# A change to a kernel

A Trainium2 kernel in raw Bass. Each change is traced through the code before it is run; then its result is given, and at the end why.

## The kernel

This version passes the check below. Parts that the changes do not touch are left out, as marked.

~~~python
import concourse.bass as bass
from concourse import mybir
from contextlib import ExitStack
P = 128
TPG = 4
GROUP = TPG * P
PIECE = 512
SLOTS = 4
TOPK = 32
PREFIX = 64
NGATHER = TOPK
COMMON = 14
CUTS = [16, 17, 18, 19, 20, 21, 23, 26, NGATHER]
ROUNDS = TOPK // 8
NAT = 4
LN_EPS = 1e-5
fp32 = mybir.dt.float32
u32 = mybir.dt.uint32
i32 = mybir.dt.int32
ALU = mybir.AluOpType
ACT = mybir.ActivationFunctionType
AX = mybir.AxisListType
RMAX = bass.bass_isa.ReduceOp.max
class Steps:
    def __init__(self, engine, semaphore, carrier):
        self.engine, self.semaphore, self.carrier = engine, semaphore, carrier
        self.base, self.turn, self.per, self.k = 0, None, 0, 0
    def value(self, k):
        return self.base + k if self.turn is None else self.turn * self.per + (self.base + k)
    def mark(self, instruction):
        instruction.then_inc(self.semaphore, 1)
        self.k += 1
        return self.k
    def settle(self, k=None, tell=None):
        self.engine.wait_ge(self.semaphore, self.value(self.k if k is None else k))
        if tell is not None:
            self.engine.sem_inc(tell, 1)
        elif self.turn is not None:
            self.engine.sem_inc(self.carrier, 1)
    def link(self, instruction, tell=None):
        self.mark(instruction)
        self.settle(tell=tell)
    def enter(self, turn, per):
        self.base, self.turn, self.per, self.k = self.base + self.k, turn, per, 0
    def leave(self, turns):
        assert self.k == self.per, (self.k, self.per)
        self.base, self.turn, self.k = self.base + turns * self.per, None, 0
def build(nc, x, adj, alpha, w0, b0, w1, w2, b2, w3, b3, out):
    N = x.shape[0]
    NT = N // P
    NG = NT // TPG
    NPC = N // PIECE
    BPP = PIECE // P
    NP = NT // 2
    K4 = NPC // SLOTS
    assert NG % 2 == 0 and NPC % SLOTS == 0
    x_v = x.rearrange("(t p) f -> p t f", p=P)
    out_v = out.rearrange("(t p) f -> p t f", p=P)
    adj_v = adj.rearrange("(g r p) (c x) -> g c p r x", p=P, r=TPG, x=PIECE)
    adj_rows = adj.rearrange("(t p) n -> t p n", p=P)
    table = nc.dram_tensor("h_table", (N + PREFIX, P), fp32).ap()
    turned = nc.dram_tensor("adj_turned", (NG, NP, P, 2 * GROUP), fp32).ap()
    turned_v = turned.rearrange("g (c k) p x -> g c p k x", k=2)
    ctx = ExitStack()
    with ctx:
        def sb(name, shape, dt=fp32):
            return ctx.enter_context(nc.sbuf_tensor(name, shape, dt))
        def pb(name, shape):
            return ctx.enter_context(nc.psum_tensor(name, shape, fp32))
        def sem(name):
            return ctx.enter_context(nc.semaphore(name))
        X = sb("X", [P, NT, P])
        H = sb("H", [P, NT, P])
        AGG = sb("AGG", [P, NT, P])
        D = sb("D", [P, max(N, 2 * NGATHER * P)])
        PIECES = sb("PIECES", [P, max(SLOTS * TPG * PIECE, N)])
        ATS = sb("ATS", [P, NAT, 2 * GROUP])
        AT = [ATS[:, i, :] for i in range(NAT)]
        aggT = sb("aggT", [P, GROUP])
        gmax = sb("gmax", [P, P])
        ident = sb("ident", [P, P])
        wnat = sb("wnat", [P, 2, P])
        W = [sb(f"W{i}", [P, P]) for i in range(4)]
        bias = sb("bias", [P, 3, P])
        alph = sb("alph", [P, 2])
        IDX = sb("IDX", [P, NT + 2, NGATHER], mybir.dt.uint16)
        idx_now = [sb(f"idx_now{i}", [P, NGATHER], u32) for i in range(2)]
        rs_part = sb("rs_part", [P, TPG, NPC])
        RS = sb("RS", [P, NT])
        DEN = sb("DEN", [P, NT])
        FLAGS = sb("FLAGS", [P, 2, NT])
        FLAGR = sb("FLAGR", [P, 2, NT])
        CTL = sb("CTL", [1, 3, NT], i32)
        ctlf = sb("ctlf", [1, 2, NT])
        sm = sb("sm", [P, 14, NT])
        dots = sb("dots", [P, NT])
        ones_col = sb("ones_col", [P, 1])
        s4 = sb("s4", [P, 10, TPG])
        f8 = sb("f8", [P, 8])
        fidx = sb("fidx", [P, TOPK], u32)
        pfx = sb("pfx", [P, 2, PREFIX])
        pfxn = sb("pfxn", [PREFIX, P])
        pieces = [PIECES[:, i * TPG * PIECE:(i + 1) * TPG * PIECE].rearrange("p (r x) -> p r x", r=TPG)
                  for i in range(SLOTS)]
        SQ = D[:, 0:N].rearrange("p (t f) -> p t f", f=P)
        pieces_t = [PIECES[:, i * TPG * PIECE:(i + 1) * TPG * PIECE].rearrange("p (b x) -> p b x", b=BPP)
                    for i in range(SLOTS)]
        ring = [D[:, i * NGATHER * P:(i + 1) * NGATHER * P].rearrange("p (k f) -> p k f", f=P) for i in range(2)]
        dacc = ATS[:, 0:2, :].rearrange("p k (b x) -> p (k b) x", b=2)
        CW = NPC * 8
        at = [0]
        def part(n):
            at[0] += n
            assert at[0] <= D.shape[1]
            return D[:, at[0] - n:at[0]]
        cand = part(TPG * CW).rearrange("p (r c e) -> p r c e", r=TPG, e=8)
        cidx = part(TPG * CW).bitcast(u32).rearrange("p (r c e) -> p r c e", r=TPG, e=8)
        cbase = part(TPG * CW).rearrange("p (r c e) -> p r c e", r=TPG, e=8)
        pos = part(TPG * CW).rearrange("p (r c e) -> p r c e", r=TPG, e=8)
# ... lines 120 to 122 left out
        ones = part(PREFIX)
        top = part(TPG * TOPK).rearrange("p (r k) -> p r k", r=TPG)
        topm = part(TPG * TOPK).rearrange("p (r k) -> p r k", r=TPG)
        topd = part(TPG * TOPK).rearrange("p (r k) -> p r k", r=TPG)
        psT = [pb(f"psT{i}", [P, 2 * GROUP]) for i in range(2)]
        psA = pb("psA", [P, GROUP])
        psN = pb("psN", [P, GROUP])
        psX = pb("psX", [P, GROUP])
        psY = pb("psY", [P, GROUP])
        junk = [psX, psY]
        s_load = sem("s_load")
        s_ident = sem("s_ident")
        ident_ready = sem("ident_ready")
        pick_constants = sem("pick_constants")
        prefix_copied = sem("prefix_copied")
        weights_transposed = sem("weights_transposed")
        carrier = {e: sem(f"carrier_{e}") for e in ("dve", "act", "pe", "sp", "pool")}
        dve_step = sem("dve_step")
        pick_step = sem("pick_step")
        act_step = sem("act_step")
        piece_loaded = [sem(f"piece_loaded{i}") for i in range(SLOTS)]
        pass_ready = sem("pass_ready")
        pair_transposed = [sem("pair_transposed")]
        piece_scanned = [sem(f"piece_scanned{q}") for q in range(3)]
# ... lines 147 to 150 left out
        nat_ready = sem("nat_ready")
        nat_copied = sem("nat_copied")
# ... lines 153 to 170 left out
        piece_multiplied = [sem(f"piece_multiplied{q}") for q in (1, 2)]
# ... lines 172 to 175 left out
        prefix_t = sem("prefix_t")
        prefix_scanned = sem("prefix_scanned")
        prefix_n = sem("prefix_n")
        prefix_ready = sem("prefix_ready")
        table_stored = sem("table_stored")
        idx_staged = sem("idx_staged")
        gathered = [sem(f"gathered{i}") for i in range(2)]
        reduced = sem("reduced")
        gather_step = sem("gather_step")
        x_done = sem("x_done")
        s_out = sem("s_out")
        block = ctx.enter_context(nc.Block())
        LOADS = 9 * 16
        PICK = 22 + 2 * ROUNDS * TPG
        SCAN = [2 * TPG, TPG, TPG]
        FULL = 16 * NGATHER
        def tiles_of(A, g):
            return A[:, bass.ds(g * TPG, TPG)]
        @block.sync
        def _(sp):
            sp.dma_start(X[:, :, :], x_v).then_inc(s_load, 16)
            sp.dma_start(wnat[:, 0, :], w0).then_inc(s_load, 16)
            sp.dma_start(wnat[:, 1, :], w2).then_inc(s_load, 16)
            sp.dma_start(W[1][:, :], w1).then_inc(s_load, 16)
            sp.dma_start(W[3][:, :], w3).then_inc(s_load, 16)
            for n, b in enumerate((b0, b2, b3)):
                sp.dma_start(bias[:, n, :], b.partition_broadcast(P)).then_inc(s_load, 16)
            sp.dma_start(alph[:, 0:1], alpha.partition_broadcast(P)).then_inc(s_load, 16)
            def load_pieces(q):
                with sp.Fori(0, NG) as g:
                    for c in range(NPC):
                        sp.wait_ge(pair_transposed[q], g * (2 * NPC) + 2 * (c + 1))
                        sp.sem_inc(carrier["sp"], 1)
                        sp.wait_ge(piece_scanned[q], g * (NPC * SCAN[q]) + SCAN[q] * (c + 1))
                        if q == 0:
                            sp.sem_inc(carrier["sp"], 1)
                            sp.wait_ge(piece_summed, g * NPC + (c + 1))
                        sp.sem_inc(carrier["sp"], 1)
                        sp.dma_start(pieces[c % SLOTS], adj_v[bass.ds(g, 1), c, :, :, :])\
                          .then_inc(piece_loaded[c % SLOTS], 16)
            def load_turned(q):
                with sp.Fori(0, NG) as g:
                    for c in range(NPC):
                        sp.wait_ge(piece_multiplied[q - 1], g * NPC + (c + 1))
                        sp.sem_inc(carrier["sp"], 1)
                        sp.wait_ge(piece_scanned[q], g * (NPC * SCAN[q]) + SCAN[q] * (c + 1))
                        sp.sem_inc(carrier["sp"], 1)
                        sp.dma_start(PIECES[:, (c % SLOTS) * TPG * PIECE:(c % SLOTS + 1) * TPG * PIECE]
                                     .rearrange("p (k x) -> p k x", k=2), turned_v[bass.ds(g, 1), c, :, :, :])\
                          .then_inc(piece_loaded[c % SLOTS], 16)
            load_pieces(0)
            sp.wait_ge(ctl_ready, 1)
            any_general = sp.value_load(CTL[0:1, 2, 0:1], min_val=0, max_val=1)
            with sp.If(any_general > 0):
                with sp.Fori(0, NT) as t:
                    general = sp.value_load(CTL[0:1, 1, bass.ds(t, 1)], min_val=0, max_val=1)
                    sp.wait_ge(row_used, t + 1)
                    sp.sem_inc(carrier["sp"], 1)
                    with sp.If(general > 0):
                        sp.dma_start(PIECES[:, 0:N], adj_rows[bass.ds(t, 1), :, :]).then_inc(row_loaded, 16)
                    with sp.Else():
                        sp.dma_start(PIECES[0:16, 0:8], adj_rows[0, 0:16, 0:8]).then_inc(row_loaded, 16)
            sp.wait_ge(turned_stored, 1)
            load_turned(1)
            sp.wait_ge(h_ready, 1)
            sp.dma_start(table[0:N, :].rearrange("(t p) f -> p t f", p=P), AGG[:, :, :]).then_inc(table_stored, 16)
            sp.wait_ge(prefix_ready, 1)
            sp.dma_start(table[N:N + PREFIX, :], pfxn[:, :]).then_inc(table_stored, 16)
            load_turned(2)
            sp.wait_ge(x_done, 1)
            sp.dma_start(out_v, X[:, :, :]).then_inc(s_out, 16)
            sp.wait_ge(s_out, 16)
            sp.wait_ge(table_stored, 32)
        @block.gpsimd
        def _(pool):
            pool.memset(ident[:, :], 0.0).then_inc(s_ident, 1)
            pool.wait_ge(s_ident, 1)
            pool.affine_select(out=ident[:, :], in_=ident[:, :], compare_op=ALU.not_equal, fill=1.0,
                               base=0, pattern=[[-1, P]], channel_multiplier=1).then_inc(ident_ready, 1)
            pool.memset(IDX[:, NT:NT + 2, :], 0).then_inc(ident_ready, 1)
            pool.wait_ge(pass_ready, 1)
            pool.memset(ones, 1.0).then_inc(pick_constants, 1)
            pool.iota(cbase, [[0, TPG], [PIECE, NPC], [0, 8]], base=1, channel_multiplier=0,
                      allow_small_or_imprecise_dtypes=True).then_inc(pick_constants, 1)
            pool.sem_inc(pair_free, NAT)
            with pool.Fori(0, NG) as g:
                def landed(k):
                    pool.wait_ge(pair_stored[k % NAT], g * (16 * (NP // NAT)) + 16 * (k // NAT + 1))
                    pool.sem_inc(pair_free, 1)
                for k in range(NP):
                    pool.wait_ge(pair_copied, g * NP + (k + 1 + 2))
                    pool.sem_inc(carrier["pool"], 1)
                    pool.dma_start(turned[bass.ds(g, 1), k, :, :], AT[k % NAT]).then_inc(pair_stored[k % NAT], 16)
                    if k >= 2:
                        landed(k - 2)
                landed(NP - 2)
                landed(NP - 1)
            pool.sem_inc(turned_stored, 1)
            pool.wait_ge(flags_ready, 1)
            pool.partition_all_reduce(FLAGR[:, :, :].rearrange("p a t -> p (a t)"),
                                      FLAGS[:, :, :].rearrange("p a t -> p (a t)"), P, RMAX)\
                .then_inc(flags_reduced, 1)
            def gather(par, k, inc):
                pool.indirect_dma_start(ring[par][:, k, :], None, table,
                                        bass.IndirectOffsetOnAxis(ap=idx_now[par][:, k:k + 1], axis=0))\
                    .then_inc(gathered[par], inc)
            def gathers(par, n, cuts):
                def leaf(count):
                    for k in range(COMMON, count):
                        share = (NGATHER - COMMON) * (k + 1 - COMMON) // (count - COMMON) - \
                            (NGATHER - COMMON) * (k - COMMON) // (count - COMMON)
                        gather(par, k, 16 * share)
                if len(cuts) == 1:
                    leaf(cuts[0])
                    return
                with pool.If(n < cuts[0] + 1):
                    leaf(cuts[0])
                with pool.Else():
                    gathers(par, n, cuts[1:])
            pool.wait_ge(ctl_ready, 1)
            pool.wait_ge(table_stored, 32)
            with pool.Fori(0, NT // 2) as i:
                for par in range(2):
                    n = pool.value_load(CTL[0:1, 0, bass.ds(i * 2 + par, 1)], min_val=1, max_val=NGATHER)
                    pool.wait_ge(idx_staged, i * 2 + (par + 1))
                    pool.sem_inc(carrier["pool"], 1)
                    for k in range(COMMON):
                        gather(par, k, 16)
                    gathers(par, n, CUTS)
        @block.tensor
        def _(pe):
# ... lines 307 to 310 left out
            def project(n, w):
                with pe.Fori(0, NG // 2) as i:
                    for h in range(2):
                        pe.wait_ge(staged, i * 2 + (n * NG + h + 1))
                        for r in range(TPG):
                            last = nc.tensor.transpose(psT[h][:, r * P:(r + 1) * P],
                                                       AT[h][:, r * P:(r + 1) * P], ident[:, :])
                        last.then_inc(stage_read, 1)
                    for h, ps in enumerate((psX, psY)):
                        pe.wait_ge(hT_copied, i * 2 + (n * NG + h + 1))
                        pe.wait_ge(proj_out, i * 2 + (n * NG + h + 1))
                        for r in range(TPG):
                            last = nc.tensor.matmul(ps[:, r * P:(r + 1) * P],
                                                    AT[h][:, GROUP + r * P:GROUP + (r + 1) * P], W[w][:, :],
                                                    start=True, stop=True)
                        last.then_inc(projected, 1)
            def turn_back(g, q):
                pe.wait_ge(acc_copied, g + (q * NG + 2))
                pe.wait_ge(nat_copied, g + (q * NG + 1))
                for r in range(TPG):
                    last = nc.tensor.transpose(psN[:, r * P:(r + 1) * P], aggT[:, r * P:(r + 1) * P], ident[:, :])
                last.then_inc(nat_ready, 1)
            def turned_pass(q):
                pe.wait_ge(pass_ready, q + 1)
                with pe.Fori(0, NG) as g:
                    for c in range(NPC):
                        pe.wait_ge(piece_loaded[c % SLOTS], g * (16 * K4) + 16 * (q * NG * K4 + c // SLOTS + 1))
                        if c == 0:
                            pe.wait_ge(acc_copied, g + (q * NG + 1))
                        for b in range(BPP):
                            j = BPP * c + b
                            last = nc.tensor.matmul(psA[:, :], H[:, j, :], pieces_t[c % SLOTS][:, b, :],
                                                    start=(j == 0), stop=(j == NT - 1))
                        last.then_inc(piece_multiplied[q - 1], 1)
                    turn_back(g, q)
                    pe.wait_ge(dots_summed, g + ((q - 1) * NG + 1))
                    pe.wait_ge(den_step, g + ((q - 1) * NG + 1))
                    for r in range(TPG):
                        last = nc.tensor.matmul(psX[:, r:r + 1], dacc[:, 0, r * P:(r + 1) * P], ones_col[:, :],
                                                start=True, stop=True)
                    last.then_inc(den_ready, 1)
            def adjacency_pass(q):
                pe.wait_ge(pass_ready, q + 1)
                with pe.Fori(0, NG) as g:
                    def turn_pair(k):
                        if k % 2 == 0:
                            c = k // 2
                            pe.wait_ge(piece_loaded[c % SLOTS], g * (16 * K4) + 16 * (q * NG * K4 + c // SLOTS + 1))
                        pe.wait_ge(pair_copied, g * NP + (q * NG * NP + k + 1))
                        for b in range(2):
                            x0 = (k % 2) * 2 * P + b * P
                            for r in range(TPG):
                                last = nc.tensor.transpose(psT[k % 2][:, b * GROUP + r * P:b * GROUP + (r + 1) * P],
                                                           pieces[(k // 2) % SLOTS][:, r, x0:x0 + P], ident[:, :])
                        last.then_inc(pair_transposed[q], 1)
                    turn_pair(0)
                    for k in range(NP):
                        if k + 1 < NP:
                            turn_pair(k + 1)
                        pe.wait_ge(pair_copied, g * NP + (q * NG * NP + k + 1 + 2))
                        if k == 0:
                            pe.wait_ge(acc_copied, g + (q * NG + 1))
                        for b in range(2):
                            j = 2 * k + b
                            last = nc.tensor.matmul(psA[:, :], H[:, j, :], AT[k % NAT][:, b * GROUP:(b + 1) * GROUP],
                                                    start=(j == 0), stop=(j == NT - 1))
                        last.then_inc(pair_used, 1)
                    turn_back(g, q)
            pe.sem_inc(pair_transposed[0], 2 * SLOTS)
            pe.sem_inc(pair_used, NAT)
            pe.sem_inc(piece_multiplied[0], SLOTS)
            pe.sem_inc(stage_read, 2)
            pe.sem_inc(nat_ready, 1)
            pe.sem_inc(projected, 2)
            project(0, 0)
            adjacency_pass(0)
            project(1, 1)
            turned_pass(1)
            pe.sem_inc(piece_multiplied[1], SLOTS)
            project(2, 2)
            pe.wait_ge(h_ready, 1)
            nc.tensor.transpose(psX[:, 0:PREFIX], AGG[0:PREFIX, 0, :], ident[0:PREFIX, 0:PREFIX]).then_inc(prefix_t, 1)
            pe.wait_ge(prefix_scanned, 1)
            nc.tensor.transpose(psY[0:PREFIX, 0:P], pfx[:, 1, :], ident[:, :]).then_inc(prefix_n, 1)
            turned_pass(2)
            project(3, 3)
        @block.scalar
        def _(act):
            st = Steps(act, act_step, carrier["act"])
            asked = [0]
            def job(out, in_, func, **kw):
                asked[0] += 1
                act.wait_ge(for_act, asked[0])
                nc.scalar.activation(out, in_, func, **kw).then_inc(from_act, 1)
            def project(n, dest):
                with act.Fori(0, NG // 2) as i:
                    for h in range(2):
                        act.wait_ge(stage_read, i * 2 + (n * NG + h + 1 + 2))
                        act.wait_ge(projected, i * 2 + (n * NG + h + 1))
                        act.sem_inc(carrier["act"], 1)
                        nc.scalar.activation(AT[h][:, GROUP:2 * GROUP], psT[h][:, 0:GROUP], ACT.Copy)\
                            .then_inc(hT_copied, 1)
                    for h, ps in enumerate((psX, psY)):
                        act.wait_ge(projected, i * 2 + (n * NG + h + 1 + 2))
                        act.sem_inc(carrier["act"], 1)
                        nc.scalar.activation(tiles_of(dest, i * 2 + h), ps[:, :], ACT.Copy).then_inc(proj_out, 1)
            def adjacency_pass(q):
                with act.Fori(0, NG) as g:
                    if q == 0:
                        st.enter(g, TPG * NPC)
                    for k in range(NP):
                        act.wait_ge(pair_transposed[q], g * NP + (k + 1 + 2 * SLOTS))
                        act.wait_ge(pair_used, g * NP + (k + 1))
                        act.wait_ge(pair_free, g * NP + (k + 1))
                        nc.scalar.activation(AT[k % NAT], psT[k % 2][:, :], ACT.Copy).then_inc(pair_copied, 1)
                        if q == 0 and k % 2 == 1:
                            c = k // 2
                            if c == 0:
                                act.wait_ge(rs_reduced, g + 1)
                                act.sem_inc(carrier["act"], 1)
                            act.wait_ge(piece_loaded[c % SLOTS], g * (16 * K4) + 16 * (c // SLOTS + 1))
                            act.sem_inc(carrier["act"], 1)
                            for r in range(TPG):
# ... lines 434 to 442 left out
            def copy_sums(g, q):
                act.wait_ge(nat_ready, g + (q * NG + 1))
                act.sem_inc(carrier["act"], 1)
                nc.scalar.activation(aggT[:, :], psA[:, :], ACT.Copy).then_inc(acc_copied, 1)
                act.wait_ge(nat_ready, g + (q * NG + 2))
                act.sem_inc(carrier["act"], 1)
                nc.scalar.activation(tiles_of(AGG, g), psN[:, :], ACT.Copy).then_inc(nat_copied, 1)
            def turned_pass(q):
                with act.Fori(0, NG) as g:
                    act.wait_ge(piece_multiplied[q - 1], g * NPC + (NPC + SLOTS))
                    act.sem_inc(carrier["act"], 1)
                    copy_sums(g, q)
            def artanh():
                job(sm[:, 13, :], sm[:, 12, :], ACT.Ln)
            def layernorm():
                job(SQ, H[:, :, :], ACT.Square)
                job(sm[:, 1, :], sm[:, 0, :], ACT.Sqrt)
            act.sem_inc(piece_summed, SLOTS)
            act.sem_inc(pair_copied, 2)
            act.sem_inc(acc_copied, 1)
            act.sem_inc(nat_copied, 1)
            act.sem_inc(proj_out, 2)
            act.wait_ge(weights_transposed, 1)
            st.mark(nc.scalar.activation(W[0][:, :], psX[:, 0:P], ACT.Copy))
            st.mark(nc.scalar.activation(W[2][:, :], psX[:, P:2 * P], ACT.Copy))
            st.settle()
            layernorm()
            project(0, H)
            adjacency_pass(0)
            job(H[:, :, :], H[:, :, :], ACT.Copy, scale=alph[:, 1:2])
            layernorm()
            job(SQ, H[:, :, :], ACT.Square)
# ... lines 475 to 487 left out
            job(SQ, AGG[:, :, :], ACT.Square)
            job(sm[:, 2, :], sm[:, 2, :], ACT.Sqrt)
            job(sm[:, 3, :], sm[:, 2, :], ACT.Tanh)
            layernorm()
            project(2, AGG)
            act.wait_ge(prefix_t, 1)
            nc.scalar.activation(pfx[:, 0, :], psX[:, 0:PREFIX], ACT.Copy).then_inc(prefix_copied, 1)
            act.wait_ge(prefix_n, 1)
            nc.scalar.activation(pfxn[:, :], psY[0:PREFIX, 0:P], ACT.Copy).then_inc(prefix_ready, 1)
            layernorm()
            job(SQ, H[:, :, :], ACT.Square)
            job(sm[:, 3, :], sm[:, 3, :], ACT.Sqrt)
            turned_pass(2)
            job(SQ, AGG[:, :, :], ACT.Square)
            job(sm[:, 2, :], sm[:, 2, :], ACT.Sqrt)
            artanh()
            job(sm[:, 4, :], sm[:, 4, :], ACT.Tanh, scale=0.5)
            artanh()
            project(3, AGG)
            job(SQ, AGG[:, :, :], ACT.Square)
            job(sm[:, 2, :], sm[:, 2, :], ACT.Sqrt)
            job(sm[:, 3, :], sm[:, 2, :], ACT.Tanh)
        @block.vector
        def _(dve):
# ... lines 512 to 515 left out
            def S(k):
                return sm[:, k, :]
            def ask():
                asked[0] += 1
                dve.sem_inc(for_act, 1)
                dve.wait_ge(from_act, asked[0])
            def by_row(a):
                return a.unsqueeze(2).to_broadcast([P, NT, P])
            def by_feature(n):
                return bias[:, n, :].unsqueeze(1).to_broadcast([P, NT, P])
            def layernorm():
                link(v.tensor_reduce(S(0), X[:, :, :], AX.X, ALU.add))
                link(v.tensor_scalar(S(0), S(0), -1.0 / P, None, ALU.mult))
                link(v.tensor_tensor(H[:, :, :], X[:, :, :], by_row(S(0)), ALU.add))
                ask()
                link(v.tensor_reduce(S(0), SQ, AX.X, ALU.add))
                link(v.tensor_scalar(S(0), S(0), 1.0 / P, LN_EPS, ALU.mult, ALU.add))
                ask()
                link(v.reciprocal(S(1), S(1)))
                link(v.scalar_tensor_tensor(H[:, :, :], H[:, :, :], 0.0, by_row(S(1)), ALU.max, ALU.mult))
            def squares(k):
                ask()
                link(v.tensor_reduce(S(k), SQ, AX.X, ALU.add))
            def artanh(out, y):
                a, q, y2, m = S(12), S(11), S(10), S(9)
                link(v.tensor_scalar(q, y, -1.0, 1.0, ALU.mult, ALU.add))
                link(v.reciprocal(q, q))
                link(v.scalar_tensor_tensor(a, y, 1.0, q, ALU.add, ALU.mult))
                ask()
                link(v.tensor_tensor(y2, y, y, ALU.mult))
                link(v.tensor_scalar(q, y2, 1.0 / 13, None, ALU.mult))
                for k in (11, 9, 7, 5, 3):
                    link(v.scalar_tensor_tensor(q, q, 1.0 / k, y2, ALU.add, ALU.mult))
                link(v.scalar_tensor_tensor(q, q, 1.0, y, ALU.add, ALU.mult))
                link(v.tensor_scalar(m, y, 0.25, None, ALU.is_lt))
                link(v.scalar_tensor_tensor(q, S(13), -0.5, q, ALU.mult, ALU.add))
                link(v.tensor_tensor(q, q, m, ALU.mult))
                link(v.scalar_tensor_tensor(out, S(13), 0.5, q, ALU.mult, ALU.add))
            def project(n, src):
                with dve.Fori(0, NG // 2) as i:
                    for h in range(2):
                        dve.wait_ge(stage_read, i * 2 + (n * NG + h + 1))
                        dve.sem_inc(carrier["dve"], 1)
                        v.tensor_copy(AT[h][:, 0:GROUP], tiles_of(src, i * 2 + h)).then_inc(staged, 1)
                dve.wait_ge(proj_out, (n + 1) * NG + 2)
# ... lines 561 to 630 left out
            def dot_pass(q):
                dt_ = Steps(dve, piece_scanned[q], carrier["dve"])
                dt_.base = SCAN[q] * SLOTS
                with dve.Fori(0, NG) as g:
                    dt_.enter(g, BPP * NPC)
                    st.enter(g, 3)
                    for c in range(NPC):
                        dve.wait_ge(piece_loaded[c % SLOTS], g * (16 * K4) + 16 * (q * NG * K4 + c // SLOTS + 1))
                        dve.sem_inc(carrier["dve"], 1)
                        for b in range(BPP):
                            piece, scale = pieces_t[c % SLOTS][:, b, :], dots[:, c * BPP + b:c * BPP + b + 1]
                            if c == 0:
                                dt_.mark(v.tensor_scalar(dacc[:, b, :], piece, scale, None, ALU.mult))
                            else:
                                dt_.settle(dt_.k + 1 - BPP)
                                dt_.mark(v.scalar_tensor_tensor(dacc[:, b, :], piece, scale, dacc[:, b, :],
                                                                ALU.mult, ALU.add))
                    dt_.settle()
                    mark(v.tensor_tensor(dacc[:, 0:2, :], dacc[:, 0:2, :], dacc[:, 2:4, :], ALU.add))
                    settle()
                    mark(v.tensor_tensor(dacc[:, 0, :], dacc[:, 0, :], dacc[:, 1, :], ALU.add))
                    settle(tell=dots_summed)
                    dve.wait_ge(den_ready, g + ((q - 1) * NG + 1))
                    dve.sem_inc(carrier["dve"], 1)
                    mark(v.tensor_copy(tiles_of(DEN[:, :], g), psX[:, 0:TPG]))
                    settle(tell=den_step)
                dt_.leave(NG)
                st.leave(NG)
                dve.wait_ge(nat_copied, (q + 1) * NG + 1)
            def general_form():
                STEPS = 3 * ROUNDS
# ... lines 662 to 682 left out
            link(v.memset(ones_col[:, :], 1.0))
            def reduce_gathers(par, n, cuts):
                def reduce():
                    v.tensor_reduce(gmax[:, :], ring[par][:, 0:cuts[0], :].rearrange("p k f -> p f k"),
                                    AX.X, ALU.max).then_inc(gather_step, 1)
                if len(cuts) == 1:
                    reduce()
                    return
                with dve.If(n < cuts[0] + 1):
                    reduce()
                with dve.Else():
                    reduce_gathers(par, n, cuts[1:])
            def add_expmap(least):
                squares(2)
                link(v.tensor_scalar(S(2), S(2), least, None, ALU.max))
                ask()
                ask()
                link(v.reciprocal(S(2), S(2)))
                link(v.tensor_tensor(S(3), S(3), S(2), ALU.mult))
                link(v.tensor_tensor(AGG[:, :, :], AGG[:, :, :], by_row(S(3)), ALU.mult))
                link(v.tensor_tensor(X[:, :, :], X[:, :, :], AGG[:, :, :], ALU.add))
            def give_pieces(q):
                dve.sem_inc(piece_scanned[q], SCAN[q] * SLOTS)
            sc = Steps(dve, piece_scanned[0], carrier["dve"])
# ... lines 707 to 720 left out
            dve.sem_inc(flags_ready, 1)
            dve.wait_ge(nat_copied, NG + 1)
            link(v.tensor_scalar(S(2), RS[:, :], alph[:, 0:1], alph[:, 1:2], ALU.mult, ALU.add))
            link(v.tensor_scalar(S(3), S(2), 0.0, None, ALU.is_equal))
# ... lines 725 to 802 left out
            link(v.tensor_scalar(AGG[:, :, :], AGG[:, :, :], 0.0, None, ALU.max))
            add_expmap(1e-30)
            layernorm()
            project(2, H)
            link(v.tensor_tensor(AGG[:, :, :], AGG[:, :, :], by_feature(1), ALU.add), tell=h_ready)
            dve.wait_ge(prefix_copied, 1)
            link(v.tensor_tensor_scan(pfx[:, 1, :], pfx[:, 0, :], pfx[:, 0, :], -3.0e38, ALU.max, ALU.max),
                 tell=prefix_scanned)
            gr = Steps(dve, gather_step, carrier["dve"])
            for par in range(2):
                gr.link(v.tensor_copy(idx_now[par][:, :], IDX[:, par, :]), tell=idx_staged)
            with dve.Fori(0, NT // 2) as i:
                gr.enter(i, 6)
                for par in range(2):
                    n = dve.value_load(CTL[0:1, 0, bass.ds(i * 2 + par, 1)], min_val=1, max_val=NGATHER)
                    dve.wait_ge(gathered[par], i * FULL + FULL)
                    dve.sem_inc(carrier["dve"], 1)
                    reduce_gathers(par, n, CUTS)
                    gr.k += 1
                    gr.settle()
                    t = i * 2 + par
                    gr.mark(v.tensor_tensor(X[:, bass.ds(t, 1), :], X[:, bass.ds(t, 1), :],
                                            gmax[:, :].unsqueeze(1), ALU.add))
                    gr.mark(v.tensor_copy(idx_now[par][:, :], IDX[:, bass.ds(t + 2, 1), :]))
                    gr.settle(tell=idx_staged)
            gr.leave(NT // 2)
            give_pieces(2)
            layernorm()
            squares(2)
            link(v.tensor_scalar(S(2), S(2), -1.0, 1.0, ALU.mult, ALU.add))
            link(v.reciprocal(S(2), S(2)))
            link(v.tensor_scalar(S(7), S(2), 2.0, 1e7, ALU.mult, ALU.min))
            link(v.tensor_scalar(S(3), RS[:, :], 1.0, None, ALU.add))
            ask()
            link(v.reciprocal(dots[:, :], S(3)))
            link(v.tensor_tensor(H[:, :, :], H[:, :, :], by_row(dots[:, :]), ALU.mult), tell=pass_ready)
            dot_pass(2)
            link(v.tensor_tensor(S(5), DEN[:, :], dots[:, :], ALU.add))
            link(v.scalar_tensor_tensor(S(5), S(7), -1.0, S(5), ALU.add, ALU.mult))
            link(v.reciprocal(S(5), S(5)))
            link(v.tensor_tensor(S(5), S(5), S(7), ALU.mult))
            link(v.tensor_tensor(AGG[:, :, :], AGG[:, :, :], H[:, :, :], ALU.add))
            link(v.tensor_tensor(AGG[:, :, :], AGG[:, :, :], by_row(S(5)), ALU.mult))
            squares(2)
            link(v.tensor_scalar(S(2), S(2), 1e-30, None, ALU.max))
            ask()
            link(v.tensor_scalar(S(3), S(2), 1e-7, 1.0 - 1e-7, ALU.max, ALU.min))
            artanh(S(4), S(3))
            ask()
            link(v.reciprocal(S(5), S(3)))
            link(v.tensor_tensor(S(8), S(4), S(5), ALU.mult))
# ... lines 854 to 865 left out
_INS = ["x", "adj", "L0_gnn_alpha", "L0_gnn_W", "L0_gnn_b", "L1_gnn_W", "L2_gnn_W", "L2_gnn_b", "L3_gnn_W",
        "L3_gnn_b"]
def kernel(**inputs):
# ... lines 869 to 873 left out
    for name in _INS:
        a = np.ascontiguousarray(inputs[name])
        arrays[f"in_{name}"] = a
        args.append(nc.dram_tensor(f"in_{name}", a.shape, mybir.dt.from_np(a.dtype), kind="ExternalInput").ap())
    out = nc.dram_tensor("out_x", inputs["x"].shape, mybir.dt.float32, kind="ExternalOutput").ap()
# ... lines 879 to 882 left out
~~~

## The check

Each version is built for the chip and then run in the instruction-level simulator with its race detector on. The run must end, and the outputs must be finite and agree with the reference within bounds. A version can fail by a data race, a semaphore race, a deadlock, NaN or inf, wrong values, a read of memory that it has not written, or a refusal by the build. The simulator fills memory that was never written with NaN and refuses most reads of bytes that still belong to an earlier tile.

## Change 1, to the kernel above

~~~diff
--- before.py
+++ after.py
@@ -13,6 +13,7 @@
 CUTS = [16, 17, 18, 19, 20, 21, 23, 26, NGATHER]
 ROUNDS = TOPK // 8
 NAT = 4
+CHUNKS = 8
 LN_EPS = 1e-5
 fp32 = mybir.dt.float32
 u32 = mybir.dt.uint32
@@ -53,7 +54,9 @@
     BPP = PIECE // P
     NP = NT // 2
     K4 = NPC // SLOTS
-    assert NG % 2 == 0 and NPC % SLOTS == 0
+    CT = NT // CHUNKS
+    PPC = CT // BPP
+    assert NG % 2 == 0 and NPC % SLOTS == 0 and CT % BPP == 0
     x_v = x.rearrange("(t p) f -> p t f", p=P)
     out_v = out.rearrange("(t p) f -> p t f", p=P)
     adj_v = adj.rearrange("(g r p) (c x) -> g c p r x", p=P, r=TPG, x=PIECE)
@@ -61,6 +64,7 @@
     table = nc.dram_tensor("h_table", (N + PREFIX, P), fp32).ap()
     turned = nc.dram_tensor("adj_turned", (NG, NP, P, 2 * GROUP), fp32).ap()
     turned_v = turned.rearrange("g (c k) p x -> g c p k x", k=2)
+    h3 = nc.dram_tensor("h3_rows", (N, P), fp32).ap().rearrange("(t p) f -> p t f", p=P)
     ctx = ExitStack()
     with ctx:
         def sb(name, shape, dt=fp32):
@@ -100,6 +104,9 @@
         fidx = sb("fidx", [P, TOPK], u32)
         pfx = sb("pfx", [P, 2, PREFIX])
         pfxn = sb("pfxn", [PREFIX, P])
+        xc = sb("xc", [P, 2, P])
+        tsc = sb("tsc", [P, 2, 4])
+        eps_col = sb("eps_col", [P, 1])
         pieces = [PIECES[:, i * TPG * PIECE:(i + 1) * TPG * PIECE].rearrange("p (r x) -> p r x", r=TPG)
                   for i in range(SLOTS)]
         SQ = D[:, 0:N].rearrange("p (t f) -> p t f", f=P)
@@ -107,6 +114,11 @@
                     for i in range(SLOTS)]
         ring = [D[:, i * NGATHER * P:(i + 1) * NGATHER * P].rearrange("p (k f) -> p k f", f=P) for i in range(2)]
         dacc = ATS[:, 0:2, :].rearrange("p k (b x) -> p (k b) x", b=2)
+        Hc = [ATS[:, i, 0:CT * P].rearrange("p (t f) -> p t f", f=P) for i in range(2)]
+        sumT = [ATS[:, 2, i * GROUP:(i + 1) * GROUP] for i in range(2)]
+        dotT = [ATS[:, 3, i * GROUP:(i + 1) * GROUP] for i in range(2)]
+        ACC = AGG[:, :, :].rearrange("p (g r) f -> p g (r f)", r=TPG)
+        DOT = H[:, :, :].rearrange("p (g r) f -> p g (r f)", r=TPG)
         CW = NPC * 8
         at = [0]
         def part(n):
@@ -129,6 +141,7 @@
         psN = pb("psN", [P, GROUP])
         psX = pb("psX", [P, GROUP])
         psY = pb("psY", [P, GROUP])
+        acc = [psA, psY]
         junk = [psX, psY]
         s_load = sem("s_load")
         s_ident = sem("s_ident")
@@ -182,6 +195,14 @@
         gathered = [sem(f"gathered{i}") for i in range(2)]
         reduced = sem("reduced")
         gather_step = sem("gather_step")
+        centered = sem("centered")
+        rooted = sem("rooted")
+        scaled = sem("scaled")
+        tiles_made = sem("tiles_made")
+        h3_stored = [sem(f"h3_stored{i}") for i in range(2)]
+        h3_loaded = sem("h3_loaded")
+        sums_added = sem("sums_added")
+        ring_done = sem("ring_done")
         x_done = sem("x_done")
         s_out = sem("s_out")
         block = ctx.enter_context(nc.Block())
@@ -191,6 +212,10 @@
         FULL = 16 * NGATHER
         def tiles_of(A, g):
             return A[:, bass.ds(g * TPG, TPG)]
+        def chunk_piece(c, i, m, h):
+            k = m * PPC + h
+            return (i * (4 * PPC) + (c * NG * PPC + k), k % SLOTS,
+                    i * (16 * PPC) + 16 * (2 * NG * K4 + c * (CT // 2) * PPC + k // SLOTS + 1))
         @block.sync
         def _(sp):
             sp.dma_start(X[:, :, :], x_v).then_inc(s_load, 16)
@@ -241,7 +266,23 @@
             sp.dma_start(table[0:N, :].rearrange("(t p) f -> p t f", p=P), AGG[:, :, :]).then_inc(table_stored, 16)
             sp.wait_ge(prefix_ready, 1)
             sp.dma_start(table[N:N + PREFIX, :], pfxn[:, :]).then_inc(table_stored, 16)
-            load_turned(2)
+            for c in range(CHUNKS):
+                with sp.Fori(0, CT // 2) as i:
+                    for m in range(4):
+                        for h in range(PPC):
+                            n, slot, _ = chunk_piece(c, i, m, h)
+                            sp.wait_ge(piece_multiplied[1], n + 1)
+                            sp.sem_inc(carrier["sp"], 1)
+                            sp.wait_ge(piece_scanned[2], (n + 1) * SCAN[2])
+                            sp.sem_inc(carrier["sp"], 1)
+                            sp.dma_start(PIECES[:, slot * TPG * PIECE:(slot + 1) * TPG * PIECE]
+                                         .rearrange("p (k x) -> p k x", k=2),
+                                         turned_v[bass.ds(i * 4 + m, 1), c * PPC + h, :, :, :])\
+                              .then_inc(piece_loaded[slot], 16)
+            sp.wait_ge(ring_done, 1)
+            for par in range(2):
+                sp.wait_ge(h3_stored[par], 16 * CHUNKS // 2)
+            sp.dma_start(D[:, 0:N].rearrange("p (t f) -> p t f", f=P), h3).then_inc(h3_loaded, 16)
             sp.wait_ge(x_done, 1)
             sp.dma_start(out_v, X[:, :, :]).then_inc(s_out, 16)
             sp.wait_ge(s_out, 16)
@@ -376,6 +417,38 @@
                                                     start=(j == 0), stop=(j == NT - 1))
                         last.then_inc(pair_used, 1)
                     turn_back(g, q)
+            def chunk_products():
+                def finish(g):
+                    pe.wait_ge(sums_added, g + ((CHUNKS - 1) * NG + 3))
+                    pe.wait_ge(nat_copied, g + (2 * NG + 1))
+                    p = finished[0] % 2
+                    finished[0] += 1
+                    for r in range(TPG):
+                        nc.tensor.matmul(psX[:, bass.ds(g * TPG + r, 1)], dotT[p][:, r * P:(r + 1) * P],
+                                         ones_col[:, :], start=True, stop=True)
+                    for r in range(TPG):
+                        last = nc.tensor.transpose(psN[:, r * P:(r + 1) * P], sumT[p][:, r * P:(r + 1) * P],
+                                                   ident[:, :])
+                    last.then_inc(nat_ready, 1)
+                finished = [0]
+                for c in range(CHUNKS):
+                    pe.wait_ge(tiles_made, (c + 1) * CT + 2)
+                    with pe.Fori(0, CT // 2) as i:
+                        for m in range(4):
+                            pe.wait_ge(sums_added, i * 4 + (c * NG + m + 1))
+                            for h in range(PPC):
+                                _, slot, loaded = chunk_piece(c, i, m, h)
+                                pe.wait_ge(piece_loaded[slot], loaded)
+                                for b in range(BPP):
+                                    j = h * BPP + b
+                                    last = nc.tensor.matmul(acc[m % 2][:, :], Hc[c % 2][:, j, :],
+                                                            pieces_t[slot][:, b, :],
+                                                            start=(j == 0), stop=(j == CT - 1))
+                                last.then_inc(piece_multiplied[1], 1)
+                            if c == CHUNKS - 1 and m:
+                                finish(i * 4 + (m - 1))
+                        if c == CHUNKS - 1:
+                            finish(i * 4 + 3)
             pe.sem_inc(pair_transposed[0], 2 * SLOTS)
             pe.sem_inc(pair_used, NAT)
             pe.sem_inc(piece_multiplied[0], SLOTS)
@@ -392,7 +465,7 @@
             nc.tensor.transpose(psX[:, 0:PREFIX], AGG[0:PREFIX, 0, :], ident[0:PREFIX, 0:PREFIX]).then_inc(prefix_t, 1)
             pe.wait_ge(prefix_scanned, 1)
             nc.tensor.transpose(psY[0:PREFIX, 0:P], pfx[:, 1, :], ident[:, :]).then_inc(prefix_n, 1)
-            turned_pass(2)
+            chunk_products()
             project(3, 3)
         @block.scalar
         def _(act):
@@ -452,6 +525,30 @@
                     act.wait_ge(piece_multiplied[q - 1], g * NPC + (NPC + SLOTS))
                     act.sem_inc(carrier["act"], 1)
                     copy_sums(g, q)
+            def chunk_tiles():
+                for c in range(CHUNKS):
+                    if c >= 2:
+                        act.wait_ge(piece_multiplied[1], (c - 1) * NG * PPC + SLOTS)
+                        act.wait_ge(h3_stored[c % 2], 16 * (c // 2))
+                    with act.Fori(0, CT // 2) as i:
+                        st.enter(i, 2)
+                        for par in range(2):
+                            t = i * 2 + (c * CT + par)
+                            act.wait_ge(centered, t + 1)
+                            act.sem_inc(carrier["act"], 1)
+                            st.mark(nc.scalar.activation(psX[:, par * P:(par + 1) * P], xc[:, par, :], ACT.Square,
+                                                         accum_out=tsc[:, par, 1:2]))
+                            st.settle()
+                            nc.scalar.activation(tsc[:, par, 2:3], tsc[:, par, 1:2], ACT.Sqrt, scale=1.0 / P,
+                                                 bias=eps_col[:, :]).then_inc(rooted, 1)
+                            act.wait_ge(scaled, t + 1)
+                            act.sem_inc(carrier["act"], 1)
+                            nc.scalar.activation(Hc[c % 2][:, bass.ds(i * 2 + par, 1), :],
+                                                 xc[:, par, :].unsqueeze(1), ACT.Relu,
+                                                 scale=tsc[:, par, 3:4]).then_inc(tiles_made, 1)
+                    st.leave(CT // 2)
+                    act.wait_ge(tiles_made, (c + 1) * CT + 2)
+                    nc.scalar.dma_start(h3[:, c * CT:(c + 1) * CT, :], Hc[c % 2])                      .then_inc(h3_stored[c % 2], 16)
             def artanh():
                 job(sm[:, 13, :], sm[:, 12, :], ACT.Ln)
             def layernorm():
@@ -462,6 +559,7 @@
             act.sem_inc(acc_copied, 1)
             act.sem_inc(nat_copied, 1)
             act.sem_inc(proj_out, 2)
+            act.sem_inc(tiles_made, 2)
             act.wait_ge(weights_transposed, 1)
             st.mark(nc.scalar.activation(W[0][:, :], psX[:, 0:P], ACT.Copy))
             st.mark(nc.scalar.activation(W[2][:, :], psX[:, P:2 * P], ACT.Copy))
@@ -494,10 +592,13 @@
             nc.scalar.activation(pfx[:, 0, :], psX[:, 0:PREFIX], ACT.Copy).then_inc(prefix_copied, 1)
             act.wait_ge(prefix_n, 1)
             nc.scalar.activation(pfxn[:, :], psY[0:PREFIX, 0:P], ACT.Copy).then_inc(prefix_ready, 1)
-            layernorm()
-            job(SQ, H[:, :, :], ACT.Square)
             job(sm[:, 3, :], sm[:, 3, :], ACT.Sqrt)
-            turned_pass(2)
+            chunk_tiles()
+            with act.Fori(0, NG) as g:
+                act.wait_ge(nat_ready, g + (2 * NG + 2))
+                act.sem_inc(carrier["act"], 1)
+                nc.scalar.activation(tiles_of(AGG, g), psN[:, :], ACT.Copy).then_inc(nat_copied, 1)
+            job(H[:, :, :], SQ, ACT.Square)
             job(SQ, AGG[:, :, :], ACT.Square)
             job(sm[:, 2, :], sm[:, 2, :], ACT.Sqrt)
             artanh()
@@ -692,6 +793,59 @@
                     reduce()
                 with dve.Else():
                     reduce_gathers(par, n, cuts[1:])
+            def gathered_tile(c, i, par):
+                n = dve.value_load(CTL[0:1, 0, bass.ds(i * 2 + (c * CT + par), 1)], min_val=1, max_val=NGATHER)
+                dve.wait_ge(gathered[par], i * FULL + (c * CT // 2 + 1) * FULL)
+                dve.sem_inc(carrier["dve"], 1)
+                reduce_gathers(par, n, CUTS)
+                gr.k += 1
+                gr.settle()
+                t = i * 2 + (c * CT + par)
+                gr.mark(v.tensor_copy(idx_now[par][:, :], IDX[:, bass.ds(t + 2, 1), :]))
+                gr.mark(v.tensor_tensor(X[:, bass.ds(t, 1), :], X[:, bass.ds(t, 1), :],
+                                        gmax[:, :].unsqueeze(1), ALU.add))
+                gr.settle(tell=idx_staged)
+                gr.link(v.tensor_reduce(tsc[:, par, 0:1], X[:, bass.ds(t, 1), :], AX.X, ALU.add))
+                gr.link(v.tensor_scalar(tsc[:, par, 0:1], tsc[:, par, 0:1], -1.0 / P, None, ALU.mult))
+                dve.wait_ge(tiles_made, t + 1)
+                dve.sem_inc(carrier["dve"], 1)
+                gr.link(v.tensor_scalar(xc[:, par, :].unsqueeze(1), X[:, bass.ds(t, 1), :], tsc[:, par, 0:1], None,
+                                        ALU.add), tell=centered)
+            def scale_tile(c, i, par):
+                t = i * 2 + (c * CT + par)
+                dve.wait_ge(rooted, t + 1)
+                dve.sem_inc(carrier["dve"], 1)
+                gr.link(v.reciprocal(tsc[:, par, 3:4], tsc[:, par, 2:3]))
+                gr.link(v.tensor_tensor(tsc[:, par, 3:4], tsc[:, par, 3:4], dots[:, bass.ds(t, 1)], ALU.mult),
+                        tell=scaled)
+            def chunk_dots(c, i, m):
+                g = i * 4 + m
+                for h in range(PPC):
+                    _, slot, loaded = chunk_piece(c, i, m, h)
+                    dve.wait_ge(piece_loaded[slot], loaded)
+                    dve.sem_inc(carrier["dve"], 1)
+                    for b in range(BPP):
+                        j = c * CT + h * BPP + b
+                        so_far = DOT[:, bass.ds(g, 1), :]
+                        to = so_far
+                        if c == CHUNKS - 1 and h * BPP + b == CT - 1:
+                            dve.wait_ge(nat_ready, g + 2 * NG)
+                            dve.sem_inc(carrier["dve"], 1)
+                            to = dotT[m % 2].unsqueeze(1)
+                        dt_.settle()
+                        dt_.mark(v.scalar_tensor_tensor(to, pieces_t[slot][:, b:b + 1, :], dots[:, j:j + 1], so_far,
+                                                        ALU.mult, ALU.add))
+            def add_sums(c, i, m):
+                g = i * 4 + m
+                n, _, _ = chunk_piece(c, i, m, PPC - 1)
+                dve.wait_ge(piece_multiplied[1], n + (SLOTS + 1))
+                dve.sem_inc(carrier["dve"], 1)
+                if c == CHUNKS - 1:
+                    dve.wait_ge(nat_ready, g + 2 * NG)
+                    dve.sem_inc(carrier["dve"], 1)
+                    dt_.settle()
+                to = sumT[m % 2].unsqueeze(1) if c == CHUNKS - 1 else ACC[:, bass.ds(g, 1), :]
+                sa.mark(v.tensor_tensor(to, acc[m % 2][:, :].unsqueeze(1), ACC[:, bass.ds(g, 1), :], ALU.add))
             def add_expmap(least):
                 squares(2)
                 link(v.tensor_scalar(S(2), S(2), least, None, ALU.max))
@@ -809,39 +963,64 @@
             link(v.tensor_tensor_scan(pfx[:, 1, :], pfx[:, 0, :], pfx[:, 0, :], -3.0e38, ALU.max, ALU.max),
                  tell=prefix_scanned)
             gr = Steps(dve, gather_step, carrier["dve"])
+            dt_ = Steps(dve, piece_scanned[2], carrier["dve"])
+            give_pieces(2)
+            dt_.base = SCAN[2] * SLOTS
+            sa = Steps(dve, sums_added, carrier["dve"])
+            dve.sem_inc(sums_added, 2)
+            sa.base = 2
             for par in range(2):
                 gr.link(v.tensor_copy(idx_now[par][:, :], IDX[:, par, :]), tell=idx_staged)
-            with dve.Fori(0, NT // 2) as i:
-                gr.enter(i, 6)
-                for par in range(2):
-                    n = dve.value_load(CTL[0:1, 0, bass.ds(i * 2 + par, 1)], min_val=1, max_val=NGATHER)
-                    dve.wait_ge(gathered[par], i * FULL + FULL)
-                    dve.sem_inc(carrier["dve"], 1)
-                    reduce_gathers(par, n, CUTS)
-                    gr.k += 1
-                    gr.settle()
-                    t = i * 2 + par
-                    gr.mark(v.tensor_tensor(X[:, bass.ds(t, 1), :], X[:, bass.ds(t, 1), :],
-                                            gmax[:, :].unsqueeze(1), ALU.add))
-                    gr.mark(v.tensor_copy(idx_now[par][:, :], IDX[:, bass.ds(t + 2, 1), :]))
-                    gr.settle(tell=idx_staged)
-            gr.leave(NT // 2)
-            give_pieces(2)
-            layernorm()
-            squares(2)
+            link(v.tensor_scalar(S(3), RS[:, :], 1.0, None, ALU.add))
+            ask()
+            mark(v.reciprocal(dots[:, :], S(3)))
+            mark(v.memset(H[:, :, :], 0.0))
+            mark(v.memset(eps_col[:, :], LN_EPS))
+            dve.wait_ge(table_stored, 32)
+            mark(v.memset(AGG[:, :, :], 0.0))
+            settle()
+            for c in range(CHUNKS + 1):
+                with dve.Fori(0, CT // 2) as i:
+                    tiles, dense = c < CHUNKS, c > 0
+                    if tiles:
+                        gr.enter(i, 16)
+                    if dense:
+                        dt_.enter(i, 4 * PPC * BPP)
+                        sa.enter(i, 4)
+                    for m in range(4):
+                        if tiles and m % 2 == 0:
+                            gathered_tile(c, i, m // 2)
+                        if dense:
+                            chunk_dots(c - 1, i, m)
+                        if tiles and m % 2 == 1:
+                            scale_tile(c, i, m // 2)
+                        if dense and m:
+                            add_sums(c - 1, i, m - 1)
+                    if dense:
+                        add_sums(c - 1, i, 3)
+                if tiles:
+                    gr.leave(CT // 2)
+                if dense:
+                    dt_.leave(CT // 2)
+                    sa.leave(CT // 2)
+                if c == CHUNKS - 1:
+                    dve.sem_inc(ring_done, 1)
+            dve.wait_ge(nat_copied, 3 * NG + 1)
+            dve.wait_ge(h3_loaded, 16)
+            mark(v.tensor_copy(DEN[:, :], psX[:, 0:NT]))
+            mark(v.tensor_tensor(AGG[:, :, :], AGG[:, :, :], SQ, ALU.add))
+            settle()
+            ask()
+            link(v.tensor_reduce(S(2), H[:, :, :], AX.X, ALU.add))
+            link(v.tensor_scalar(S(3), RS[:, :], 1.0, None, ALU.add))
+            link(v.tensor_tensor(S(2), S(2), S(3), ALU.mult))
             link(v.tensor_scalar(S(2), S(2), -1.0, 1.0, ALU.mult, ALU.add))
             link(v.reciprocal(S(2), S(2)))
             link(v.tensor_scalar(S(7), S(2), 2.0, 1e7, ALU.mult, ALU.min))
-            link(v.tensor_scalar(S(3), RS[:, :], 1.0, None, ALU.add))
-            ask()
-            link(v.reciprocal(dots[:, :], S(3)))
-            link(v.tensor_tensor(H[:, :, :], H[:, :, :], by_row(dots[:, :]), ALU.mult), tell=pass_ready)
-            dot_pass(2)
             link(v.tensor_tensor(S(5), DEN[:, :], dots[:, :], ALU.add))
             link(v.scalar_tensor_tensor(S(5), S(7), -1.0, S(5), ALU.add, ALU.mult))
             link(v.reciprocal(S(5), S(5)))
             link(v.tensor_tensor(S(5), S(5), S(7), ALU.mult))
-            link(v.tensor_tensor(AGG[:, :, :], AGG[:, :, :], H[:, :, :], ALU.add))
             link(v.tensor_tensor(AGG[:, :, :], AGG[:, :, :], by_row(S(5)), ALU.mult))
             squares(2)
             link(v.tensor_scalar(S(2), S(2), 1e-30, None, ALU.max))
~~~

### Trace

1. Hunks in order.
 - Constants: `CHUNKS = 8`, `CT = NT // 8`, `PPC = CT // BPP`, and one more assert.
 - DRAM `h3_rows`. SBUF `xc`, `tsc`, `eps_col`.
 - Views: `Hc` on ATS 0/1, `sumT` on ATS 2, `dotT` on ATS 3, `ACC` over AGG, `DOT` over H. `acc = [psA, psY]`.
 - Semaphores `centered`, `rooted`, `scaled`, `tiles_made`, `h3_stored`, `h3_loaded`, `sums_added`, `ring_done`, and the helper `chunk_piece`.
 - SP: chunked piece loads replace `load_turned(2)`, then h3 goes into D.
 - PE: `chunk_products` replaces `turned_pass(2)`.
 - ACT: `chunk_tiles`, the psN copies and a new Square job. `layernorm`, one Square job and `turned_pass(2)` go.
 - DVE: `gathered_tile`, `scale_tile`, `chunk_dots` and `add_sums` replace the gather loop, `layernorm` and `dot_pass(2)`. `give_pieces(2)` moves earlier.

2. Shapes. N is not printed, so NT = 64 is used: NG 16, NPC 16, K4 4, CT 8, PPC 2. `Hc` needs CT*P = 1024 columns, exactly one ATS row. CT//2 trips of four groups give 16 = NG. For NT = 32, CT = 4 and PPC = 1, and 2*4 = 8 = NG. Added SBUF is about 1 KiB, so no sum is needed.

3. Piece counts. A chunk issues NG*PPC = 32 pieces and each trip uses every slot PPC times. Passes 0 and 1 each filled a slot NG*K4 times, hence `2 * NG * K4`. First trip, k = 0: wait 16*(128+1). Trip 1, k = 5 (slot 1): 32 + 16*(128+1+1), the 132nd load of that slot, which is right. SP needs `piece_multiplied[1]` >= n+1 with a seed of 4, so piece n-4 is multiplied; `(n + 1) * SCAN[2]` with a seed of 16 means piece n-4 is scanned by four dots. Piece `c * PPC + h` holds source blocks `c*CT + h*BPP + b`, which match `Hc[c % 2][:, j, :]` and `dots[:, j:j + 1]`.

4. Is the earlier `give_pieces(2)` a licence to overwrite PIECES too soon? DVE reaches it after its pass-1 dots, and PE's seed follows `turn_back`, whose wait on `acc_copied` needs the last pass-1 product complete. PIECES is apart from the gather ring in D.

5. Step counters. A `gathered_tile` advances `gr` by 1 + 2 + 3 = 6 and a `scale_tile` by 2; two of each give 16, as in `gr.enter(i, 16)`. `dt_` takes 4*PPC*BPP marks and `sa` takes 4. The two staging links before the loop enter `base` through `enter`. The `leave` asserts hold.

6. Gathers. Pool still waits for `idx_staged` t+1; DVE staged 2, then one per tile after the reduction and the index copy. `(c * CT // 2 + 1) * FULL` plus `i * FULL` is tile-pair number + 1 times FULL. The last index read is row NT+1, inside IDX.

7. ACT/DVE exchange, tile t. `centered` follows a settled write of `xc`. Could DVE overwrite `xc[:, par, :]` while tile t-2 is being read? It waits for `tiles_made` t+1 with a seed of 2, so t-1 Relus are done, tile t-2 included. ACT settles Square before Sqrt reads the sum; `rooted` gates the reciprocal, `scaled` gates Relu. `tsc` column 3 has the same guard as `xc`; columns 1 and 2 are rewritten only after a later `centered`. `eps_col` is set and settled before the first `centered`.

8. PSUM. Square uses psX as scratch. The prefix read of psX finished before `prefix_n` through DVE and PE. PE next writes psX in `finish`, after all NT+2 of `tiles_made`. Thus both banks change owners in order.

9. Products and sums. For global group G = c*NG + g, PE waits for `sums_added` G+1 with a seed of 2, so group G-2 has left that bank. DVE waits for n+5, the last piece of the group plus the seed. Is AGG read after write on DVE unprotected, since `sa` never settles? The add of group G waits for its product, which waited for adds through G-2; the earlier add of the same columns is G-NG. That chain orders it. The first add follows the settled memset of AGG, itself behind `table_stored` 32.

10. Last chunk. `nat_ready` is 2*NG+1 on entry. Writing dotT or sumT for g waits for g + 2*NG, meaning group g-2 is finished; both sides alternate by parity. `finish(g)` waits for 7*NG+g+3, the add of g, and `add_sums` settles the dots first. ACT copies psN into AGG group g only after that. The dot matmuls precede the transposes that carry `nat_ready`; the Trainium skill says matmuls complete in program order. Clearing bits by start leaves psX's other columns' data intact.

11. Could this form a cycle? In the last chunk, dots(G) wait for finish(G-2). PE runs that after products(G-1), and it needs add(G-2), which DVE issued before dots(G). finish(G-1) needs add(G-1), which follows dots(G); pieces of G need only group G-2 multiplied and scanned when PPC is 2. The final `add_sums(..., 3)` needs finish(1), placed at m = 2. Across chunks, ACT chunk c needs products of c-2, whose adds DVE ended in iteration c-1. PE's chunk c-1 needs tiles scaled in that same iteration. No wait points forward.

12. Hc reuse waits for products `(c - 1) * NG * PPC + SLOTS` and `16 * (c // 2)` of that store semaphore. Four stores per parity give the 64 SP expects. D is reloaded after `ring_done`, when every ring reduction has settled. DVE reads SQ after `h3_loaded`.

13. Removed lines. `pass_ready` of pass 2 and its waiter both go, as do pass 2's `dots_summed`, `den_step` and `acc_copied`. Jobs pair up: one Sqrt ask, one Square of SQ, then the unchanged ones.

14. Values. Relu with scale rstd*dots equals the old normalised, scaled row. Its squared sum is multiplied by RS+1, undoing dots squared. DEN column g*TPG+r is tile 4g+r; AGG gets the own row from SQ.

15. Legality. Each add has one PSUM input; operand shapes are [P,1,512] throughout; GpSimd gains no PSUM operand. A register-held column of psX as a PE output is new; nothing printed forbids it.

16. Weighing. No fault was found. The riskiest access is the new double use of ATS, H and AGG; in the last chunk `dve.wait_ge(nat_ready, g + 2 * NG)` and PE's `sums_added` wait close it for dotT and sumT. What remains is how the builder takes the enlarged unrolled control flow, which the lines do not show. The forecast is a pass.

Verdict before the run: it passes the check (chance of passing: 80 in 100).

### Result

The version passed the check.

## Why change 1 passed

A near version failed with a semaphore race:

~~~text
SemaphoreRace: Activation (I-4979) waits for semaphore $170 h3_stored >= 16, which can be met by Activation (I-4920) (incremented it to 16) and also by Activation (I-4975) (incremented it to 32): on hardware the wait may pass after either.
~~~

From that version to this one:

~~~diff
--- before.py
+++ after.py
@@ -200,5 +200,5 @@
         scaled = sem("scaled")
         tiles_made = sem("tiles_made")
-        h3_stored = sem("h3_stored")
+        h3_stored = [sem(f"h3_stored{i}") for i in range(2)]
         h3_loaded = sem("h3_loaded")
         sums_added = sem("sums_added")
@@ -281,5 +281,6 @@
                               .then_inc(piece_loaded[slot], 16)
             sp.wait_ge(ring_done, 1)
-            sp.wait_ge(h3_stored, 16 * CHUNKS)
+            for par in range(2):
+                sp.wait_ge(h3_stored[par], 16 * CHUNKS // 2)
             sp.dma_start(D[:, 0:N].rearrange("p (t f) -> p t f", f=P), h3).then_inc(h3_loaded, 16)
             sp.wait_ge(x_done, 1)
@@ -529,5 +530,5 @@
                     if c >= 2:
                         act.wait_ge(piece_multiplied[1], (c - 1) * NG * PPC + SLOTS)
-                        act.wait_ge(h3_stored, 16 * (c - 1))
+                        act.wait_ge(h3_stored[c % 2], 16 * (c // 2))
                     with act.Fori(0, CT // 2) as i:
                         st.enter(i, 2)
@@ -548,5 +549,5 @@
                     st.leave(CT // 2)
                     act.wait_ge(tiles_made, (c + 1) * CT + 2)
-                    nc.scalar.dma_start(h3[:, c * CT:(c + 1) * CT, :], Hc[c % 2]).then_inc(h3_stored, 16)
+                    nc.scalar.dma_start(h3[:, c * CT:(c + 1) * CT, :], Hc[c % 2])                      .then_inc(h3_stored[c % 2], 16)
             def artanh():
                 job(sm[:, 13, :], sm[:, 12, :], ACT.Ln)
~~~

The riskiest spot is the reuse of `Hc[c % 2]` while earlier stores to `h3` may still be reading those bytes.

The near version put all eight stores on one semaphore, and at c = 2 waited for `16 * (c - 1)` = 16. The stores of chunks 0 and 1 could then both be in flight. The message says so: I-4979's wait for 16 can be met by I-4920 (to 16) or by I-4975 (to 32). That these are the c = 2 wait and the stores of chunks 0 and 1 follows from the values.

This version uses `h3_stored[c % 2]`, so before the wait only stores of that parity have counted, and the next one is issued after it. At c = 2 only chunk 0's store counts; at c = 7 the wait is 48, met by chunks 1, 3 and 5. SP's 64 per parity is four stores.

The rule is in the message, and the Trainium skill's DMA page agrees: with two DMAs in flight on one semaphore, the later one's engine completions can fill the earlier one's count. On a chip the Relu could then overwrite `Hc[0]` before chunk 0's store had read it (not run).

The trace in hindsight. The forecast was right. Step 12 came closest: it counts `16 * (c // 2)` and the 64 correctly, but never says that one store per semaphore is in flight at a wait. That is what the near version lacked, and step 16 names the double use of ATS, H and AGG as riskiest instead.

Step 15 is false as written: "Each add has one PSUM input; operand shapes are [P,1,512] throughout". Of the adds, only `add_sums` reads PSUM; `chunk_dots` reads SBUF alone, and the `gathered_tile` add takes X and `gmax`, [P,1,128].

Step 11's order holds only within a trip: `finish(i * 4 + 3)` and `add_sums(c - 1, i, 3)` run at the end of their trip, before the next trip's products and dots; the run did not deadlock. Step 2's NT = 64 is assumed. The pass settles step 16's doubt about the builder.

To carry over. When a change stores from alternating buffers and reuses each after a wait, check that no DMA beyond those the wait counts can count on that semaphore before the wait, unless it is ordered after their increments; one semaphore per buffer does this here.
